# A change to a kernel

A Trainium2 kernel in raw Bass. Each change is traced through the code before it is run; then its result is given, and at the end why.

## The inputs

From the reference program:

~~~python
kernel_name = 'mk_decoder_postln_d1_seqx_r8_a3f4e9'
~~~

The reference program's inputs, by name, type and shape:

~~~text
x: float32 [4, 256, 256]
ctx_2048: float32 [4, 256, 256]
L0_attn_Wq1: float32 [256, 128]
L0_attn_Wq2: float32 [128, 512]
L0_attn_Wk1: float32 [256, 128]
L0_attn_Wk2: float32 [128, 512]
L0_attn_Wv: float32 [256, 512]
L0_attn_Wo: float32 [512, 256]
L0_attn_norm_w: float32 [512]
L0_ffn_w_gate: float32 [1024, 256]
L0_ffn_w_up: float32 [1024, 256]
L0_ffn_w_down: float32 [256, 1024]
~~~

## The kernel

This version passes the check below. Parts that the changes do not touch are left out, as marked.

~~~python
from contextlib import ExitStack
import concourse.bass as bass
from concourse import mybir
F32 = mybir.dt.float32
F32R = mybir.dt.float32r
ALU = mybir.AluOpType
ACT = mybir.ActivationFunctionType
AX_X = mybir.AxisListType.X
P = 128
B = 4
T = 256
TT = T // P
E = 256
EC = E // P
HD = 128
C = 512
CC = C // P
H = 8
D = T // H
Q = P // D
HP = H // 2
F = 1024
FC = F // P
FP = FC // 2
RMS_EPS = 1e-6
LN_EPS = 1e-5
STACK = 3 * D
WARM_UP = 5
ATT_SCALE = float(D) ** -0.5
PLAN = {
    "act.w_high": [[0.1]],
    "act.w_v": [[0.2]],
    "dve.w_low": [[-0.1]],
    "dve.w_high": [[0.3]],
    "dve.w_v": [[0.4]],
    "sp.w_low": [[-4.0]],
    "sp.w_high": [[0.1]],
    "sp.w_v": [[0.2]],
    "sp.w_o": [[0.3]],
    "pe.low": [[0.0], [60.0], [120.0], [180.0]],
    "pe.decay": [[1.0], [61.0], [121.0], [181.0]],
    "pe.value": [[2.0], [62.0], [122.0], [182.0]],
    "pe.query": [[3.0], [63.0], [123.0], [183.0]],
    "pe.squares": [[8.0], [68.0], [128.0], [188.0]],
    "pe.mixed": [[9.0], [69.0], [129.0], [189.0]],
    "pe.scores": [[12, 13, 14, 15], [72, 73, 74, 75], [132, 133, 134, 135], [192, 193, 194, 195]],
# ... lines 47 to 50 left out
    "pe.hidden": [[30.0, 31.5, 33.0, 34.5], [90.0, 91.5, 93.0, 94.5], [150.0, 151.5, 153.0, 154.5], [210.0, 211.5, 213.0, 214.5]],
    "pe.down": [[40.0], [100.0], [160.0], [220.0]],
    "act.xt": [[0.0], [60.0], [120.0], [180.0]],
    "act.low": [[0.0], [60.0], [120.0], [180.0]],
    "act.decay": [[1.0], [61.0], [121.0], [181.0]],
    "act.query": [[3.0], [63.0], [123.0], [183.0]],
    "act.outputs": [[6.0], [66.0], [126.0], [186.0]],
    "act.weights": [[12.0, 12.1, 12.2, 12.3, 12.4, 12.5]],
    "act.x1": [[11.0], [71.0], [131.0], [191.0]],
    "act.exp": [[12.6, 13.6, 14.6, 15.6], [72.6, 73.6, 74.6, 75.6], [132.6, 133.6, 134.6, 135.6], [192.6, 193.6, 194.6, 195.6]],
# ... lines 61 to 64 left out
    "act.gate": [[31.0, 32.5, 34.0, 35.5], [91.0, 92.5, 94.0, 95.5], [151.0, 152.5, 154.0, 155.5], [211.0, 212.5, 214.0, 215.5]],
    "act.g": [[32.0, 33.5, 35.0, 36.5], [92.0, 93.5, 95.0, 96.5], [152.0, 153.5, 155.0, 156.5], [212.0, 213.5, 215.0, 216.5]],
    "dve.xt": [[0.0], [60.0], [120.0], [180.0]],
    "dve.low": [[0.0], [60.0], [120.0], [180.0]],
    "dve.recur": [[4.0], [64.0], [124.0], [184.0]],
    "dve.silu": [[5.0], [65.0], [125.0], [185.0]],
    "dve.squares": [[8.0], [68.0], [128.0], [188.0]],
    "dve.mixed": [[9.0], [69.0], [129.0], [189.0]],
    "dve.norm1": [[10.0], [70.0], [130.0], [190.0]],
# ... lines 74 to 80 left out
    "dve.down": [[40.0], [100.0], [160.0], [220.0]],
    "dve.norm3": [[45.0], [105.0], [165.0], [225.0]],
    "pool.wo": [[-1.0]],
    "pool.outputs": [[6.0], [66.0], [126.0], [186.0]],
    "pool.rms": [[8.5], [68.5], [128.5], [188.5]],
    "pool.norm1": [[10.0], [70.0], [130.0], [190.0]],
    "pool.ctx": [[9.0], [69.0], [129.0], [189.0]],
# ... lines 88 to 101 left out
def in_order(engine):
    out = []
    for name, starts in PLAN.items():
        if name.split(".")[0] == engine:
            out += [(start, len(out), name.split(".")[1], b, i)
                    for b, parts in enumerate(starts) for i, start in enumerate(parts)]
    return [(name, b, i) for _, _, name, b, i in sorted(out)]
PAIR_KINDS = ("value", "decay", "query", "scores", "turn_exp", "hidden", "down")
def decoder_layer(nc, xT, x, ctx, ctxT, w1, w2, wv, wo, norm, w_ffn, out, x1_dram):
    with ExitStack() as stack:
        def sb(name, shape, dt=F32):
            return stack.enter_context(nc.sbuf_tensor(name, shape, dt))
        def sem(name):
            return stack.enter_context(nc.semaphore(name))
        def halves(name, shape):
            return sb(name + "_hi", shape, F32R), sb(name + "_lo", shape, F32R)
        w_low = halves("w_low", [P, 2, EC, HD])
# ... lines 119 to 128 left out
        xt = halves("xt", [P, 2, EC, T])
        low = halves("low", [P, 2, T])
        dec = sb("dec", [P, CC, T])
        hid = sb("hid", [P, CC, T])
        gat = sb("gat", [P, CC, T])
        mix = sb("mix", [P, CC, T])
        o = halves("o", [P, CC, T])
        ctx_raw = sb("ctx_raw", [P, TT, E])
        ctx_h = halves("ctx_h", [P, TT, E])
        x1_h = halves("x1_h", [P, TT, E])
        ctx_t = sb("ctx_t", [P, 2, EC, T])
        c_stack = sb("c_stack", [P, H, E], F32R)
        x_stack = sb("x_stack", [P, H, E], F32R)
# ... lines 142 to 144 left out
        prob = sb("prob", [P, H, EC, E])
        total = sb("total", [P, H, EC])
        inv = sb("inv", [P, H, EC])
        raw = [prob[:, 2 * s:2 * s + 2, :, :].rearrange("p h c e -> p (h c e)") for s in range(4)]
        raw += [numer[:, s, :, :].rearrange("p h e -> p (h e)") for s in range(2)]
        low_raw = raw[0][:, 0:2 * EC * HD]
        ffn_raw = [raw[s] for s in (4, 5, 0, 1, 2, 3)]
# ... lines 152 to 155 left out
        ident = sb("ident", [P, P])
        ones = sb("ones", [P, D])
        quarter = sb("quarter", [P, 1])
# ... lines 159 to 166 left out
        pair = [stack.enter_context(nc.psum_tensor(f"pair{i}", [P, 4, 256], F32)) for i in range(3)]
        single = [stack.enter_context(nc.psum_tensor(f"single{i}", [P, 512], F32)) for i in range(2)]
# ... lines 169 to 180 left out
        low_done, low_hi, low_lo = sem("low_done"), sem("low_hi"), sem("low_lo")
        value_done, decay_done, query_done = sem("value_done"), sem("decay_done"), sem("query_done")
        tan1, tan2, a_done, kv_done = sem("tan1"), sem("tan2"), sem("a_done"), sem("kv_done")
        state_done, qtan, silu_done, out_done = sem("state_done"), sem("qtan"), sem("silu_done"), sem("out_done")
        sq_done, o_hi, o_lo = sem("sq_done"), sem("o_hi"), sem("o_lo")
# ... lines 186 to 193 left out
        ctx_hi, ctx_lo, ctx_stacked = sem("ctx_hi"), sem("ctx_lo"), sem("ctx_stacked")
        x1_hi, x1_lo, x_stacked, x_moved = sem("x1_hi"), sem("x1_lo"), sem("x_stacked"), [sem(f"x_moved{b}") for b in range(B)]
        x_out = sem("x_out")
        scores_done, top_done, shift_done, exp_done = sem("scores_done"), sem("top_done"), sem("shift_done"), sem("exp_done")
        exp_turned, prob_even, prob_odd, context_done = (sem(n) for n in ("exp_turned", "prob_even", "prob_odd", "context_done"))
        inv_done, inv_turned, inv_spread, weighed = sem("inv_done"), sem("inv_turned"), sem("inv_spread"), sem("weighed")
        x_turned, x2_hi, x2_lo = sem("x_turned"), sem("x2_hi"), sem("x2_lo")
        hidden_done, gtan, gate_done, g_done = sem("hidden_done"), sem("gtan"), sem("gate_done"), sem("g_done")
        g_hi, g_lo, down_done = sem("g_hi"), sem("g_lo"), sem("down_done")
# ... lines 203 to 207 left out
        place, before = {}, {}
        for ring, kinds in ((pair, True), (single, False)):
            held = [None] * len(ring)
            n = 0
            for step in in_order("pe"):
                if (step[0] in PAIR_KINDS) == kinds:
                    place[step] = ring[n % len(ring)]
                    before[step] = held[n % len(ring)]
                    held[n % len(ring)] = step
                    n += 1
        def wait_freed(pe, step):
            if before[step] is not None:
                kind, b, i = before[step]
                for read in freed_by[kind]:
                    pe.wait_ge(read, len(PLAN["pe." + kind][b]) * b + i + 1)
        def ffn_chunk(c, first, end):
            w = (w_gate, w_gate, w_up, w_up, w_down, w_down)[c]
            k = c % 2
            if c < 4:
                return [x[:, k, first * E:end * E] for x in w]
            return [x[:, 4 * k + first:4 * k + end, :].rearrange("p k n -> p (k n)") for x in w]
# ... lines 229 to 231 left out
        def _(sp):
            out_v = out.rearrange("b (t p) e -> b p t e", p=P)
            def load_xt(b):
                sp.dma_start(xt_raw[:, b, :], xT[b]).then_inc(in_xt[b], 16)
            def load_x(b):
                if b >= 2:
                    sp.wait_ge(x_out, 16 * (b - 1))
                    sp.wait_ge(x1_lo, b - 1)
                sp.dma_start(res_i[:, b % 2, :, :].rearrange("p t e -> p (t e)"), x[b]).then_inc(in_x[b % 2], 16)
            def load_ctx(b):
                if b >= 1:
                    sp.wait_ge(ctx_lo, b)
                sp.dma_start(ctx_raw[:, :, :].rearrange("p t e -> p (t e)"), ctx[b]).then_inc(in_ctx, 16)
            def stack_rows(dst, parts, b, done):
                for n, src in enumerate(parts):
                    to = dst[n * D:(n + 1) * D, :, :].rearrange("p (j t) e -> p j (t e)", j=Q)
                    sp.dma_start(to.bitcast(F32), src[:, :, :].rearrange("p t e -> p (t e)").bitcast(F32)).then_inc(done, 16)
            def stack_ctx(b):
                sp.wait_ge(ctx_hi, b + 1)
                sp.wait_ge(ctx_lo, b + 1)
                if b >= 1:
                    sp.wait_ge(scores_done, HP * b)
                stack_rows(c_stack, (ctx_h[0], ctx_h[1], ctx_h[0]), b, ctx_stacked)
            def stack_x(b):
                sp.wait_ge(x1_hi, b + 1)
                sp.wait_ge(x1_lo, b + 1)
                if b >= 1:
                    sp.wait_ge(scores_done, HP * b)
                stack_rows(x_stack, (x1_h[0], x1_h[0], x1_h[1]), b, x_stacked)
            def move_x(b):
                sp.wait_ge(normed[0], b + 1)
                sp.dma_start(x1_dram[b], res_i[:, b % 2, :, :].rearrange("p t e -> p (t e)")).then_inc(x_out, 16)
                sp.wait_ge(x_out, 16 * (b + 1))
                sp.dma_start(res[:, b, :, :].rearrange("p t e -> p (t e)"),
                             x1_dram[b].rearrange("(d j) e -> j d e", j=Q)).then_inc(x_moved[b], 16)
# ... lines 267 to 277 left out
            def load_w_low(b):
                sp.dma_start(low_raw, w1).then_inc(in_low, 16)
            def load_w_high(b):
                sp.dma_start(raw[1], w2).then_inc(in_high, 16)
# ... lines 282 to 295 left out
        def _(pe):
            def product(dst, weights, moving, terms, last=None):
                n = 0
                for term in terms:
                    for wn, xn in ((0, 0), (0, 1), (1, 0)):
                        ins = nc.tensor.matmul(dst, weights[wn](term), moving[xn](term),
                                               start=(n == 0), stop=(n == 3 * len(terms) - 1))
                        n += 1
                return ins
            def low_proj(b, i):
                ps = place["low", b, i]
                pe.wait_ge(low_w_hi, 1)
                pe.wait_ge(low_w_lo, 1)
                pe.wait_ge(xt_hi, b + 1)
                pe.wait_ge(xt_lo, b + 1)
                for w in range(2):
                    ins = product(ps[:, w * T:(w + 1) * T], [lambda c, h=h: w_low[h][:, w, c, :] for h in (0, 1)],
                                  [lambda c, h=h: xt[h][:, b % 2, c, :] for h in (0, 1)], range(EC))
                ins.then_inc(low_done, 1)
            def value_proj(b, i):
                ps = place["value", b, i]
                pe.wait_ge(v_w_hi, 1)
                pe.wait_ge(v_w_lo, 1)
                for cc in range(CC):
                    ins = product(ps[:, cc, :], [lambda c, h=h: w_v[h][:, c, cc * P:(cc + 1) * P] for h in (0, 1)],
                                  [lambda c, h=h: xt[h][:, b % 2, c, :] for h in (0, 1)], range(EC))
                ins.then_inc(value_done, 1)
            def high_proj(kind, b, i):
                ps = place[kind, b, i]
                w, done = (0, query_done) if kind == "query" else (1, decay_done)
                pe.wait_ge(high_w_hi, 1)
                pe.wait_ge(high_w_lo, 1)
                pe.wait_ge(low_hi, b + 1)
                pe.wait_ge(low_lo, b + 1)
                for cc in range(CC):
                    ins = product(ps[:, cc, :], [lambda c, h=h: w_high[h][:, w, cc * P:(cc + 1) * P] for h in (0, 1)],
                                  [lambda c, h=h: low[h][:, w, :] for h in (0, 1)], range(1))
                ins.then_inc(done, 1)
            def squares(b, i):
                ps = place["squares", b, i]
                pe.wait_ge(const_v, 1)
                pe.wait_ge(sq_done, b + 1)
                sq = hid[:, :, :].rearrange("p c (t j d) -> p c t j d", t=TT, j=Q)
                for cc in range(CC):
                    for j in range(Q):
                        ins = nc.tensor.matmul(ps[j * D:(j + 1) * D, 0:TT * D], ones[:, :], sq[:, cc, :, j, :],
                                               start=(cc == 0), stop=(cc == CC - 1))
                ins.then_inc(squares_done, 1)
            def mixed(b, i):
                ps = place["mixed", b, i]
                pe.wait_ge(o_w_hi, 1)
                pe.wait_ge(o_w_lo, 1)
                pe.wait_ge(o_hi, b + 1)
                pe.wait_ge(o_lo, b + 1)
                for t in range(TT):
                    ins = product(ps[:, t * E:(t + 1) * E], [lambda c, h=h: o[h][:, c, t * P:(t + 1) * P] for h in (0, 1)],
                                  [lambda c, h=h: w_o[h][:, c, :] for h in (0, 1)], range(CC))
                ins.then_inc(mixed_done, 1)
            def scores(b, i):
                ps = place["scores", b, i]
                pe.wait_ge(ctx_stacked, stacks * (b + 1))
                pe.wait_ge(x_stacked, stacks * (b + 1))
                for h in range(2):
                    for c in range(EC):
# ... lines 360 to 372 left out
                ins.then_inc(exp_turned, 1)
            def inverse(b, i):
                ps = place["inverse", b, i]
                pe.wait_ge(inv_done, b + 1)
                for t in range(TT):
                    for c in range(EC):
                        for j in range(Q):
                            ins = nc.tensor.matmul(ps[j * D:(j + 1) * D, t * E + c * P:t * E + (c + 1) * P],
                                                   inv[:, TT * j + t, c:c + 1].to_broadcast([P, D]), ident[:, :],
                                                   start=True, stop=True)
                ins.then_inc(inv_turned, 1)
            def context(b, i):
                ps = place["context", b, i]
                pe.wait_ge(prob_even, HP * (b + 1))
                pe.wait_ge(prob_odd, HP * (b + 1))
                pe.wait_ge(in_ctxt[b % 2], 16 * (b // 2 + 1))
                for t in range(TT):
                    for c in range(EC):
                        for j in range(Q):
                            first = t * P + j * D
                            ins = nc.tensor.matmul(ps[j * D:(j + 1) * D, t * E:(t + 1) * E],
                                                   ctx_t[:, b % 2, c, first:first + D], prob[:, TT * j + t, c, :],
                                                   start=(c == 0), stop=(c == EC - 1))
                ins.then_inc(context_done, 1)
# ... lines 397 to 416 left out
            def down(b, i):
# ... lines 418 to 420 left out
                for chunks in (range(FC - 2), range(FC - 2, FC)):
                    ready = FP * b + (chunks[-1] + 1) // 2
                    pe.wait_ge(g_hi, ready)
                    pe.wait_ge(g_lo, ready)
                    for t in range(TT):
                        for c in chunks:
# ... lines 427 to 429 left out
                ins.then_inc(down_done, 1)
            pe.wait_ge(const_v, 1)
            for n in range(WARM_UP):
                nc.tensor.matmul(place["low", 0, 0][0:D, 0:E], ones[:, :], gat[:, 0, :], start=True, stop=True)
            do = {"low": low_proj, "value": value_proj, "squares": squares, "mixed": mixed, "scores": scores,
                  "turn_exp": turn_exp, "inverse": inverse, "context": context,
                  "turn_x": turn_x, "hidden": hidden, "down": down,
                  "decay": lambda b, i: high_proj("decay", b, i), "query": lambda b, i: high_proj("query", b, i)}
            for kind, b, i in in_order("pe"):
                wait_freed(pe, (kind, b, i))
                do[kind](b, i)
        @block.scalar
        def _(act):
            def high(hi, raw_, done):
                nc.scalar.activation(hi, raw_, ACT.Copy).then_inc(done, 1)
            def xt_high(b, i):
                s = b % 2
                act.wait_ge(in_xt[b], 16)
                if b >= 2:
                    act.wait_ge(value_done, b - 1)
                    act.wait_ge(low_done, b - 1)
                high(xt[0][:, s, :, :].rearrange("p c t -> p (c t)"), xt_raw[:, b, :], xt_hi)
            def w_high_high(b, i):
                act.wait_ge(in_high, 16)
                high(w_high[0][:, :, :].rearrange("p w n -> p (w n)"), raw[1], high_w_hi)
# ... lines 455 to 460 left out
            def x1_high(b, i):
                act.wait_ge(normed[0], b + 1)
                if b >= 1:
                    act.wait_ge(x_stacked, stacks * b)
                nc.scalar.activation(x1_h[0][:, :, :], res_i[:, b % 2, :, :], ACT.Copy).then_inc(x1_hi, 1)
            def low_high(b, i):
                ps = place["low", b, 0]
                act.wait_ge(low_done, b + 1)
                if b >= 1:
                    act.wait_ge(query_done, b)
                nc.scalar.activation(low[0][:, :, :], ps[:, :].rearrange("p (w t) -> p w t", w=2), ACT.Copy).then_inc(low_hi, 1)
            def decay(b, i):
                ps = place["decay", b, 0]
                act.wait_ge(decay_done, b + 1)
                if b >= 1:
                    act.wait_ge(state_done, CC * b)
                if b == 0:
                    act.wait_ge(const_v, 1)
                nc.scalar.activation(dec[:, :, :], ps[:, :, :], ACT.Tanh, scale=0.5).then_inc(tan1, 1)
                act.wait_ge(tan1, b + 1)
                nc.scalar.activation(dec[:, :, :], dec[:, :, :], ACT.Tanh, bias=quarter[:, 0:1], scale=0.25).then_inc(tan2, 1)
            def query(b, i):
                ps = place["query", b, 0]
                act.wait_ge(query_done, b + 1)
                if b >= 1:
                    act.wait_ge(out_done, b)
                nc.scalar.activation(gat[:, :, :], ps[:, :, :], ACT.Tanh, scale=0.5).then_inc(qtan, 1)
            def outputs(b, i):
                act.wait_ge(out_done, b + 1)
                nc.scalar.activation(hid[:, :, :], mix[:, :, :], ACT.Square).then_inc(sq_done, 1)
                if b >= 1:
                    act.wait_ge(mixed_done, b)
                nc.scalar.activation(o[0][:, :, :], mix[:, :, :], ACT.Copy).then_inc(o_hi, 1)
            def exp(b, i):
                n = HP * b + i
                act.wait_ge(shift_done, n + 1)
                if n < 2:
                    act.wait_ge(ffn_w_lo, 2 * (n + 1))
                if n >= 2:
                    act.wait_ge(exp_turned, n - 1)
                if b >= 1:
                    act.wait_ge(inv_done, b)
                for h in range(2):
                    for c in range(EC):
                        ins = nc.scalar.activation(numer[:, n % 2, 2 * h + c, :], place["scores", b, i][:, 2 * h + c, :], ACT.Exp,
                                                   bias=shift[:, 2 * i + h, c:c + 1], scale=ATT_SCALE,
                                                   accum_out=total[:, 2 * i + h, c:c + 1])
                ins.then_inc(exp_done, 1)
# ... lines 509 to 547 left out
        def _(dve):
# ... lines 549 to 551 left out
            def rest(halves_, pattern, raw_, done):
                hi, lo = (x.rearrange(pattern) for x in halves_)
                nc.vector.tensor_tensor(lo, raw_, hi, ALU.subtract).then_inc(done, 1)
# ... lines 555 to 568 left out
                rest([x[:, :, :] for x in w_v], "p c n -> p (c n)", raw[2], v_w_lo)
            def low_rest(b, i):
                ps = place["low", b, 0]
                dve.wait_ge(low_hi, b + 1)
                nc.vector.tensor_tensor(low[1][:, :, :], ps[:, :].rearrange("p (w t) -> p w t", w=2), low[0][:, :, :],
                                        ALU.subtract).then_inc(low_lo, 1)
            def recur(b, i):
                dve.wait_ge(tan2, b + 1)
                nc.vector.tensor_scalar(dec[:, :, :], dec[:, :, :], 0.5, 0.5, ALU.mult, ALU.add).then_inc(a_done, 1)
                dve.wait_ge(a_done, b + 1)
                if b >= 1:
                    dve.wait_ge(squares_done, b)
                dve.wait_ge(value_done, b + 1)
                nc.vector.scalar_tensor_tensor(out=hid[:, :, :], in0=dec[:, :, :], scalar=1.0, in1=place["value", b, 0][:, :, :],
                                               op0=ALU.subtract, op1=ALU.mult).then_inc(kv_done, 1)
                dve.wait_ge(kv_done, b + 1)
                for cc in range(CC):
                    nc.vector.tensor_tensor_scan(hid[:, cc, :], dec[:, cc, :], hid[:, cc, :], 0.0, ALU.mult,
                                                 ALU.subtract).then_inc(state_done, 1)
            def silu(b, i):
                dve.wait_ge(qtan, b + 1)
                nc.vector.scalar_tensor_tensor(out=gat[:, :, :], in0=gat[:, :, :], scalar=1.0, in1=place["query", b, 0][:, :, :],
                                               op0=ALU.add, op1=ALU.mult).then_inc(silu_done, 1)
                dve.wait_ge(silu_done, b + 1)
                dve.wait_ge(state_done, CC * (b + 1))
                if b >= 1:
                    dve.wait_ge(sq_done, b)
                    dve.wait_ge(o_hi, b)
                    dve.wait_ge(o_lo, b)
                for cc in range(CC):
                    ins = nc.vector.tensor_tensor(mix[:, cc, :].rearrange("p (t d j) -> p t j d", t=TT, j=Q),
                                                  gat[:, cc, :].rearrange("p (t j d) -> p t j d", t=TT, j=Q),
                                                  hid[:, cc, :].rearrange("p (t j d) -> p t j d", t=TT, j=Q), ALU.mult)
                ins.then_inc(out_done, 1)
            def turn_squares(b, i):
                dve.wait_ge(squares_done, b + 1)
                if b >= 1:
                    dve.wait_ge(ms_done, b)
                nc.vector.transpose(sq_t[:, :, :].rearrange("p t d -> p (t d)"), place["squares", b, 0][:, 0:TT * 32]).then_inc(sq_turned, 1)
            def norm_stats(n, b, tile):
                if b >= 1:
# ... lines 610 to 647 left out
                nc.vector.tensor_reduce(tops, place["scores", b, i][:, :, :], AX_X, ALU.max).then_inc(top_done, 1)
# ... lines 649 to 651 left out
            def keep_turned(b, i):
# ... lines 653 to 655 left out
                if b >= 1:
                    dve.wait_ge(context_done, b)
                nc.vector.tensor_copy(prob[:, 2 * i + 1, :, :], place["turn_exp", b, i][:, 2:4, :]).then_inc(prob_odd, 1)
            def invert(b, i):
                dve.wait_ge(exp_done, HP * (b + 1))
                if b >= 1:
                    dve.wait_ge(inv_turned, b)
                nc.vector.reciprocal(inv[:, :, :], total[:, :, :]).then_inc(inv_done, 1)
            def weigh(b, i):
                dve.wait_ge(context_done, b + 1)
                dve.wait_ge(inv_spread, b + 1)
                nc.vector.tensor_tensor(inv_b[:, :, :], place["context", b, 0][:, :].rearrange("p (t e) -> p t e", t=TT),
                                        inv_b[:, :, :], ALU.mult).then_inc(weighed, 1)
                dve.wait_ge(weighed, b + 1)
                dve.wait_ge(x_moved[b], 16)
                nc.vector.tensor_tensor(res[:, b, :, :], res[:, b, :, :], inv_b[:, :, :], ALU.add).then_inc(added[1], 1)
                dve.wait_ge(added[1], b + 1)
                norm_stats(1, b, res[:, b, :, :])
# ... lines 674 to 691 left out
                nc.vector.scalar_tensor_tensor(out=res[:, b, :, :], in0=place["down", b, 0][:, 0:2 * TT:2, :], scalar=0.5,
                                               in1=res[:, b, :, :], op0=ALU.mult, op1=ALU.add).then_inc(added[2], 1)
# ... lines 694 to 703 left out
        def _(pool):
# ... lines 705 to 712 left out
            def split_ctx(b):
                pool.wait_ge(in_ctx, 16 * (b + 1))
                if b >= 1:
                    pool.wait_ge(ctx_stacked, stacks * b)
                same(ctx_h[0][:, :, :], ctx_raw[:, :, :]).then_inc(ctx_hi, 1)
                pool.wait_ge(ctx_hi, b + 1)
                nc.gpsimd.tensor_tensor(ctx_h[1][:, :, :], ctx_raw[:, :, :], ctx_h[0][:, :, :], ALU.subtract).then_inc(ctx_lo, 1)
            def split_wo():
                pool.wait_ge(in_norm, 16)
                pool.wait_ge(in_o, 16)
                ro = raw[3].rearrange("p (c n) -> p c n", c=CC)
                for c in range(CC):
                    nc.gpsimd.tensor_scalar(ro[:, c, :], ro[:, c, :], normw[:, c:c + 1], 1.0, ALU.mult, ALU.mult).then_inc(o_scaled, 1)
                pool.wait_ge(o_scaled, CC)
                same(w_o[0][:, :, :], ro).then_inc(o_w_hi, 1)
                pool.wait_ge(o_w_hi, 1)
                nc.gpsimd.tensor_tensor(w_o[1][:, :, :], ro, w_o[0][:, :, :], ALU.subtract).then_inc(o_w_lo, 1)
            def ffn_rest(b, i):
                pool.wait_ge(ffn_w_hi, i // 2 + 1)
                first = 2 * (i % 2)
                hi, lo = ffn_chunk(i // 2, first, first + 2)
                nc.gpsimd.tensor_tensor(lo, ffn_raw[i // 2][:, first * E:(first + 2) * E], hi, ALU.subtract).then_inc(ffn_w_lo, 1)
            def outputs(b, i):
                pool.wait_ge(o_hi, b + 1)
                if b >= 1:
                    pool.wait_ge(mixed_done, b)
                nc.gpsimd.tensor_tensor(o[1][:, :, :], mix[:, :, :], o[0][:, :, :], ALU.subtract).then_inc(o_lo, 1)
            def inv_root(out, var, factor, eps, ve_, done_ve, done, b):
                nc.gpsimd.tensor_scalar(ve_, var, factor, eps, ALU.mult, ALU.add).then_inc(done_ve, 1)
                pool.wait_ge(done_ve, b + 1)
                nc.gpsimd.tensor_tensor(out, ve_, power[:, :], ALU.pow).then_inc(done, 1)
            def rms_root(b, i):
                pool.wait_ge(sq_turned, b + 1)
                if b >= 1:
                    pool.wait_ge(added[0], b)
                inv_root(rms[:, :], sq_t[:, :, 0], 1.0 / C, 4 * RMS_EPS, ms[:, :], ms_done, rms_done, b)
            def norm_root(n, b):
                pool.wait_ge(mv_done[n], TT * (b + 1))
                if b >= 1:
                    pool.wait_ge(normed[n], b)
                inv_root(rstd[:, n, :], mv[:, n, :, 1], 1.0, LN_EPS, ve[:, n, :], ve_done[n], rstd_done[n], b)
            def g_rest(b, i):
                n = FP * b + i
                pool.wait_ge(g_hi, n + 1)
                nc.gpsimd.tensor_tensor(g[1][:, 2 * i:2 * i + 2, :], gu[:, n % 2, :].rearrange("p (k t) -> p k t", k=2),
                                        g[0][:, 2 * i:2 * i + 2, :], ALU.subtract).then_inc(g_lo, 1)
            do = {"outputs": outputs, "rms": rms_root, "norm1": lambda b, i: norm_root(0, b),
                  "norm2": lambda b, i: norm_root(1, b), "norm3": lambda b, i: norm_root(2, b), "g": g_rest,
                  "weights": ffn_rest, "wo": lambda b, i: split_wo(), "ctx": lambda b, i: split_ctx(b)}
            for kind, b, i in in_order("pool"):
                do[kind](b, i)
def kernel(x, ctx_2048, L0_attn_Wq1, L0_attn_Wq2, L0_attn_Wk1, L0_attn_Wk2, L0_attn_Wv, L0_attn_Wo,
           L0_attn_norm_w, L0_ffn_w_gate, L0_ffn_w_up, L0_ffn_w_down):
    import concourse.bacc as bacc
    import numpy as np
    from concourse.bass_utils import run_bass_kernel_spmd
    def rows(w):
        return w.reshape(-1, P, w.shape[-1]).transpose(1, 0, 2).reshape(P, -1)
    def channels(z):
        return z.transpose(0, 2, 1).reshape(B, EC, P, T).transpose(0, 2, 1, 3).reshape(B, P, EC * T)
    def interleaved(z):
        return z.reshape(B, TT, Q, D, E).transpose(0, 3, 2, 1, 4).reshape(B, P, TT * E)
    x, c = np.asarray(x), np.asarray(ctx_2048)
    wq1, wk1, wq2, wk2, wv, wo, norm_w, gate, up, down = (np.asarray(w) for w in (
        L0_attn_Wq1, L0_attn_Wk1, L0_attn_Wq2, L0_attn_Wk2, L0_attn_Wv, L0_attn_Wo, L0_attn_norm_w,
        L0_ffn_w_gate, L0_ffn_w_up, L0_ffn_w_down))
    arrays = {
        "xT": channels(x),
        "x": interleaved(x),
        "ctx": interleaved(c),
        "ctxT": channels(c),
        "w1": np.concatenate([rows(wq1), rows(wk1)], axis=1),
        "w2": np.concatenate([wq2, wk2], axis=1),
        "wv": rows(wv),
        "wo": rows(wo),
        "norm": norm_w.reshape(CC, P).T,
        "w_ffn": np.concatenate([rows(gate.T), rows(up.T), rows(down.T)], axis=1).reshape(P, 6, 1024),
    }
    arrays = {k: np.ascontiguousarray(v) for k, v in arrays.items()}
    nc = bacc.Bacc("TRN2", target_bir_lowering=False, num_devices=1)
    args = [nc.dram_tensor(k, v.shape, F32, kind="ExternalInput").ap() for k, v in arrays.items()]
    out = nc.dram_tensor("out", (B, T, E), F32, kind="ExternalOutput").ap()
    x1_dram = nc.dram_tensor("x1_dram", (B, P, TT * E), F32, kind="Internal").ap()
    decoder_layer(nc, *args, out, x1_dram)
    r = run_bass_kernel_spmd(nc, [arrays], core_ids=[0])
    return r.results[0]["out"]
~~~

## The check

Each version is built for the chip and then run in the instruction-level simulator with its race detector on. The run must end, and the outputs must be finite and agree with the reference within bounds. A version can fail by a data race, a semaphore race, a deadlock, NaN or inf, wrong values, a read of memory that it has not written, or a refusal by the build. The simulator fills memory that was never written with NaN and refuses most reads of bytes that still belong to an earlier tile. The race detector takes semaphore waits and drains, with what follows from them, as order. Queue order serves between TensorE's matmuls and transposes, except in the row-tile case below; on another engine it does not order a compute instruction's write after an earlier compute instruction's read, whatever the distance. It also counts as data races, when nothing orders them, two engines on one PSUM bank and 32-partition quadrant, reads included; two matmuls from different row tiles of one tiling mode into one bank and quadrant; and two Pool instructions in which different Q7 cores both read or both write the same 16 partitions, the cores being counted from each operand's start partition. A wait on an engine's compute instruction covers its earlier compute instructions. Most reads of SBUF or PSUM bytes last written under another tensor's name are refused, padding included.

## Change 1, to the kernel above

~~~diff
--- before.py
+++ after.py
@@ -28,6 +28,7 @@
 WARM_UP = 5
 ATT_SCALE = float(D) ** -0.5
 PLAN = {
+    "pool.widen": [[20.3], [80.3], [140.3], [200.3]],
     "act.w_high": [[0.1]],
     "act.w_v": [[0.2]],
     "dve.w_low": [[-0.1]],
@@ -37,10 +38,10 @@
     "sp.w_high": [[0.1]],
     "sp.w_v": [[0.2]],
     "sp.w_o": [[0.3]],
-    "pe.low": [[0.0], [60.0], [120.0], [180.0]],
-    "pe.decay": [[1.0], [61.0], [121.0], [181.0]],
-    "pe.value": [[2.0], [62.0], [122.0], [182.0]],
-    "pe.query": [[3.0], [63.0], [123.0], [183.0]],
+    "pe.low": [[0.0, 0.01], [60.0, 60.01], [120.0, 120.01], [180.0, 180.01]],
+    "pe.decay": [[1.0, 1.01], [61.0, 61.01], [121.0, 121.01], [181.0, 181.01]],
+    "pe.value": [[2.0, 2.01], [62.0, 62.01], [122.0, 122.01], [182.0, 182.01]],
+    "pe.query": [[3.0, 3.01], [63.0, 63.01], [123.0, 123.01], [183.0, 183.01]],
     "pe.squares": [[8.0], [68.0], [128.0], [188.0]],
     "pe.mixed": [[9.0], [69.0], [129.0], [189.0]],
     "pe.scores": [[12, 13, 14, 15], [72, 73, 74, 75], [132, 133, 134, 135], [192, 193, 194, 195]],
@@ -51,10 +52,10 @@
     "pe.hidden": [[30.0, 31.5, 33.0, 34.5], [90.0, 91.5, 93.0, 94.5], [150.0, 151.5, 153.0, 154.5], [210.0, 211.5, 213.0, 214.5]],
     "pe.down": [[40.0], [100.0], [160.0], [220.0]],
     "act.xt": [[0.0], [60.0], [120.0], [180.0]],
-    "act.low": [[0.0], [60.0], [120.0], [180.0]],
-    "act.decay": [[1.0], [61.0], [121.0], [181.0]],
-    "act.query": [[3.0], [63.0], [123.0], [183.0]],
-    "act.outputs": [[6.0], [66.0], [126.0], [186.0]],
+    "act.low": [[0.0, 0.01], [60.0, 60.01], [120.0, 120.01], [180.0, 180.01]],
+    "act.decay": [[1.0, 1.01], [61.0, 61.01], [121.0, 121.01], [181.0, 181.01]],
+    "act.query": [[3.0, 3.01], [63.0, 63.01], [123.0, 123.01], [183.0, 183.01]],
+    "act.outputs": [[6.0, 6.01], [66.0, 66.01], [126.0, 126.01], [186.0, 186.01]],
     "act.weights": [[12.0, 12.1, 12.2, 12.3, 12.4, 12.5]],
     "act.x1": [[11.0], [71.0], [131.0], [191.0]],
     "act.exp": [[12.6, 13.6, 14.6, 15.6], [72.6, 73.6, 74.6, 75.6], [132.6, 133.6, 134.6, 135.6], [192.6, 193.6, 194.6, 195.6]],
@@ -65,9 +66,9 @@
     "act.gate": [[31.0, 32.5, 34.0, 35.5], [91.0, 92.5, 94.0, 95.5], [151.0, 152.5, 154.0, 155.5], [211.0, 212.5, 214.0, 215.5]],
     "act.g": [[32.0, 33.5, 35.0, 36.5], [92.0, 93.5, 95.0, 96.5], [152.0, 153.5, 155.0, 156.5], [212.0, 213.5, 215.0, 216.5]],
     "dve.xt": [[0.0], [60.0], [120.0], [180.0]],
-    "dve.low": [[0.0], [60.0], [120.0], [180.0]],
-    "dve.recur": [[4.0], [64.0], [124.0], [184.0]],
-    "dve.silu": [[5.0], [65.0], [125.0], [185.0]],
+    "dve.low": [[0.0, 0.01], [60.0, 60.01], [120.0, 120.01], [180.0, 180.01]],
+    "dve.recur": [[4.0, 4.01], [64.0, 64.01], [124.0, 124.01], [184.0, 184.01]],
+    "dve.silu": [[5.0, 5.01], [65.0, 65.01], [125.0, 125.01], [185.0, 185.01]],
     "dve.squares": [[8.0], [68.0], [128.0], [188.0]],
     "dve.mixed": [[9.0], [69.0], [129.0], [189.0]],
     "dve.norm1": [[10.0], [70.0], [130.0], [190.0]],
@@ -81,7 +82,7 @@
     "dve.down": [[40.0], [100.0], [160.0], [220.0]],
     "dve.norm3": [[45.0], [105.0], [165.0], [225.0]],
     "pool.wo": [[-1.0]],
-    "pool.outputs": [[6.0], [66.0], [126.0], [186.0]],
+    "pool.outputs": [[6.0, 6.01], [66.0, 66.01], [126.0, 126.01], [186.0, 186.01]],
     "pool.rms": [[8.5], [68.5], [128.5], [188.5]],
     "pool.norm1": [[10.0], [70.0], [130.0], [190.0]],
     "pool.ctx": [[9.0], [69.0], [129.0], [189.0]],
@@ -107,6 +108,9 @@
                     for b, parts in enumerate(starts) for i, start in enumerate(parts)]
     return [(name, b, i) for _, _, name, b, i in sorted(out)]
 PAIR_KINDS = ("value", "decay", "query", "scores", "turn_exp", "hidden", "down")
+HALVED = ("low", "value", "decay", "query")
+def half(i):
+    return range(i * CC // 2, (i + 1) * CC // 2)
 def decoder_layer(nc, xT, x, ctx, ctxT, w1, w2, wv, wo, norm, w_ffn, out, x1_dram):
     with ExitStack() as stack:
         def sb(name, shape, dt=F32):
@@ -145,6 +149,7 @@
         prob = sb("prob", [P, H, EC, E])
         total = sb("total", [P, H, EC])
         inv = sb("inv", [P, H, EC])
+        inv_wide = sb("inv_wide", [P, TT, EC, Q, D])
         raw = [prob[:, 2 * s:2 * s + 2, :, :].rearrange("p h c e -> p (h c e)") for s in range(4)]
         raw += [numer[:, s, :, :].rearrange("p h e -> p (h e)") for s in range(2)]
         low_raw = raw[0][:, 0:2 * EC * HD]
@@ -196,7 +201,7 @@
         x_out = sem("x_out")
         scores_done, top_done, shift_done, exp_done = sem("scores_done"), sem("top_done"), sem("shift_done"), sem("exp_done")
         exp_turned, prob_even, prob_odd, context_done = (sem(n) for n in ("exp_turned", "prob_even", "prob_odd", "context_done"))
-        inv_done, inv_turned, inv_spread, weighed = sem("inv_done"), sem("inv_turned"), sem("inv_spread"), sem("weighed")
+        inv_widened, inv_done, inv_turned, inv_spread, weighed = sem("inv_widened"), sem("inv_done"), sem("inv_turned"), sem("inv_spread"), sem("weighed")
         x_turned, x2_hi, x2_lo = sem("x_turned"), sem("x2_hi"), sem("x2_lo")
         hidden_done, gtan, gate_done, g_done = sem("hidden_done"), sem("gtan"), sem("gate_done"), sem("g_done")
         g_hi, g_lo, down_done = sem("g_hi"), sem("g_lo"), sem("down_done")
@@ -210,7 +215,9 @@
             held = [None] * len(ring)
             n = 0
             for step in in_order("pe"):
-                if (step[0] in PAIR_KINDS) == kinds:
+                if step[0] in HALVED and step[2] > 0:
+                    before[step] = None
+                elif (step[0] in PAIR_KINDS) == kinds:
                     place[step] = ring[n % len(ring)]
                     before[step] = held[n % len(ring)]
                     held[n % len(ring)] = step
@@ -218,6 +225,8 @@
         def wait_freed(pe, step):
             if before[step] is not None:
                 kind, b, i = before[step]
+                if kind in HALVED:
+                    i = 1
                 for read in freed_by[kind]:
                     pe.wait_ge(read, len(PLAN["pe." + kind][b]) * b + i + 1)
         def ffn_chunk(c, first, end):
@@ -242,22 +251,21 @@
                 if b >= 1:
                     sp.wait_ge(ctx_lo, b)
                 sp.dma_start(ctx_raw[:, :, :].rearrange("p t e -> p (t e)"), ctx[b]).then_inc(in_ctx, 16)
-            def stack_rows(dst, parts, b, done):
-                for n, src in enumerate(parts):
+            def stack_rows(dst, parts, done):
+                for n, src, ready in parts:
+                    sp.wait_ge(*ready)
                     to = dst[n * D:(n + 1) * D, :, :].rearrange("p (j t) e -> p j (t e)", j=Q)
                     sp.dma_start(to.bitcast(F32), src[:, :, :].rearrange("p t e -> p (t e)").bitcast(F32)).then_inc(done, 16)
             def stack_ctx(b):
-                sp.wait_ge(ctx_hi, b + 1)
-                sp.wait_ge(ctx_lo, b + 1)
                 if b >= 1:
                     sp.wait_ge(scores_done, HP * b)
-                stack_rows(c_stack, (ctx_h[0], ctx_h[1], ctx_h[0]), b, ctx_stacked)
+                hi, lo = (ctx_hi, b + 1), (ctx_lo, b + 1)
+                stack_rows(c_stack, ((0, ctx_h[0], hi), (2, ctx_h[0], hi), (1, ctx_h[1], lo)), ctx_stacked)
             def stack_x(b):
-                sp.wait_ge(x1_hi, b + 1)
-                sp.wait_ge(x1_lo, b + 1)
                 if b >= 1:
                     sp.wait_ge(scores_done, HP * b)
-                stack_rows(x_stack, (x1_h[0], x1_h[0], x1_h[1]), b, x_stacked)
+                hi, lo = (x1_hi, b + 1), (x1_lo, b + 1)
+                stack_rows(x_stack, ((0, x1_h[0], hi), (1, x1_h[0], hi), (2, x1_h[1], lo)), x_stacked)
             def move_x(b):
                 sp.wait_ge(normed[0], b + 1)
                 sp.dma_start(x1_dram[b], res_i[:, b % 2, :, :].rearrange("p t e -> p (t e)")).then_inc(x_out, 16)
@@ -303,40 +311,39 @@
                         n += 1
                 return ins
             def low_proj(b, i):
-                ps = place["low", b, i]
+                ps = place["low", b, 0]
+                w = 1 - i
                 pe.wait_ge(low_w_hi, 1)
                 pe.wait_ge(low_w_lo, 1)
                 pe.wait_ge(xt_hi, b + 1)
                 pe.wait_ge(xt_lo, b + 1)
-                for w in range(2):
-                    ins = product(ps[:, w * T:(w + 1) * T], [lambda c, h=h: w_low[h][:, w, c, :] for h in (0, 1)],
-                                  [lambda c, h=h: xt[h][:, b % 2, c, :] for h in (0, 1)], range(EC))
-                ins.then_inc(low_done, 1)
+                product(ps[:, w * T:(w + 1) * T], [lambda c, h=h: w_low[h][:, w, c, :] for h in (0, 1)],
+                        [lambda c, h=h: xt[h][:, b % 2, c, :] for h in (0, 1)], range(EC)).then_inc(low_done, 1)
             def value_proj(b, i):
-                ps = place["value", b, i]
+                ps = place["value", b, 0]
                 pe.wait_ge(v_w_hi, 1)
                 pe.wait_ge(v_w_lo, 1)
-                for cc in range(CC):
+                for cc in half(i):
                     ins = product(ps[:, cc, :], [lambda c, h=h: w_v[h][:, c, cc * P:(cc + 1) * P] for h in (0, 1)],
                                   [lambda c, h=h: xt[h][:, b % 2, c, :] for h in (0, 1)], range(EC))
                 ins.then_inc(value_done, 1)
             def high_proj(kind, b, i):
-                ps = place[kind, b, i]
+                ps = place[kind, b, 0]
                 w, done = (0, query_done) if kind == "query" else (1, decay_done)
                 pe.wait_ge(high_w_hi, 1)
                 pe.wait_ge(high_w_lo, 1)
-                pe.wait_ge(low_hi, b + 1)
-                pe.wait_ge(low_lo, b + 1)
-                for cc in range(CC):
+                pe.wait_ge(low_hi, 2 * b + 2 - w)
+                pe.wait_ge(low_lo, 2 * b + 2 - w)
+                for cc in half(i):
                     ins = product(ps[:, cc, :], [lambda c, h=h: w_high[h][:, w, cc * P:(cc + 1) * P] for h in (0, 1)],
                                   [lambda c, h=h: low[h][:, w, :] for h in (0, 1)], range(1))
                 ins.then_inc(done, 1)
             def squares(b, i):
                 ps = place["squares", b, i]
                 pe.wait_ge(const_v, 1)
-                pe.wait_ge(sq_done, b + 1)
                 sq = hid[:, :, :].rearrange("p c (t j d) -> p c t j d", t=TT, j=Q)
                 for cc in range(CC):
+                    pe.wait_ge(sq_done, 2 * b + 1 + cc // 2)
                     for j in range(Q):
                         ins = nc.tensor.matmul(ps[j * D:(j + 1) * D, 0:TT * D], ones[:, :], sq[:, cc, :, j, :],
                                                start=(cc == 0), stop=(cc == CC - 1))
@@ -345,8 +352,8 @@
                 ps = place["mixed", b, i]
                 pe.wait_ge(o_w_hi, 1)
                 pe.wait_ge(o_w_lo, 1)
-                pe.wait_ge(o_hi, b + 1)
-                pe.wait_ge(o_lo, b + 1)
+                pe.wait_ge(o_hi, 2 * (b + 1))
+                pe.wait_ge(o_lo, 2 * (b + 1))
                 for t in range(TT):
                     ins = product(ps[:, t * E:(t + 1) * E], [lambda c, h=h: o[h][:, c, t * P:(t + 1) * P] for h in (0, 1)],
                                   [lambda c, h=h: w_o[h][:, c, :] for h in (0, 1)], range(CC))
@@ -373,13 +380,11 @@
                 ins.then_inc(exp_turned, 1)
             def inverse(b, i):
                 ps = place["inverse", b, i]
-                pe.wait_ge(inv_done, b + 1)
+                pe.wait_ge(inv_widened, b + 1)
                 for t in range(TT):
                     for c in range(EC):
-                        for j in range(Q):
-                            ins = nc.tensor.matmul(ps[j * D:(j + 1) * D, t * E + c * P:t * E + (c + 1) * P],
-                                                   inv[:, TT * j + t, c:c + 1].to_broadcast([P, D]), ident[:, :],
-                                                   start=True, stop=True)
+                        ins = nc.tensor.transpose(ps[:, t * E + c * P:t * E + (c + 1) * P],
+                                                  inv_wide[:, t, c, :, :].rearrange("p j d -> p (j d)"), ident[:, :])
                 ins.then_inc(inv_turned, 1)
             def context(b, i):
                 ps = place["context", b, i]
@@ -446,8 +451,8 @@
                 s = b % 2
                 act.wait_ge(in_xt[b], 16)
                 if b >= 2:
-                    act.wait_ge(value_done, b - 1)
-                    act.wait_ge(low_done, b - 1)
+                    act.wait_ge(value_done, 2 * (b - 1))
+                    act.wait_ge(low_done, 2 * (b - 1))
                 high(xt[0][:, s, :, :].rearrange("p c t -> p (c t)"), xt_raw[:, b, :], xt_hi)
             def w_high_high(b, i):
                 act.wait_ge(in_high, 16)
@@ -465,32 +470,36 @@
                 nc.scalar.activation(x1_h[0][:, :, :], res_i[:, b % 2, :, :], ACT.Copy).then_inc(x1_hi, 1)
             def low_high(b, i):
                 ps = place["low", b, 0]
-                act.wait_ge(low_done, b + 1)
-                if b >= 1:
-                    act.wait_ge(query_done, b)
-                nc.scalar.activation(low[0][:, :, :], ps[:, :].rearrange("p (w t) -> p w t", w=2), ACT.Copy).then_inc(low_hi, 1)
+                w = 1 - i
+                act.wait_ge(low_done, 2 * b + i + 1)
+                if b >= 1:
+                    act.wait_ge((decay_done, query_done)[i], 2 * b)
+                nc.scalar.activation(low[0][:, w, :], ps[:, w * T:(w + 1) * T], ACT.Copy).then_inc(low_hi, 1)
             def decay(b, i):
                 ps = place["decay", b, 0]
-                act.wait_ge(decay_done, b + 1)
-                if b >= 1:
-                    act.wait_ge(state_done, CC * b)
+                cs = slice(half(i)[0], half(i)[-1] + 1)
+                act.wait_ge(decay_done, 2 * b + i + 1)
+                if b >= 1:
+                    act.wait_ge(state_done, CC * (b - 1) + CC // 2 * (i + 1))
                 if b == 0:
                     act.wait_ge(const_v, 1)
-                nc.scalar.activation(dec[:, :, :], ps[:, :, :], ACT.Tanh, scale=0.5).then_inc(tan1, 1)
-                act.wait_ge(tan1, b + 1)
-                nc.scalar.activation(dec[:, :, :], dec[:, :, :], ACT.Tanh, bias=quarter[:, 0:1], scale=0.25).then_inc(tan2, 1)
+                nc.scalar.activation(dec[:, cs, :], ps[:, cs, :], ACT.Tanh, scale=0.5).then_inc(tan1, 1)
+                act.wait_ge(tan1, 2 * b + i + 1)
+                nc.scalar.activation(dec[:, cs, :], dec[:, cs, :], ACT.Tanh, bias=quarter[:, 0:1], scale=0.25).then_inc(tan2, 1)
             def query(b, i):
                 ps = place["query", b, 0]
-                act.wait_ge(query_done, b + 1)
-                if b >= 1:
-                    act.wait_ge(out_done, b)
-                nc.scalar.activation(gat[:, :, :], ps[:, :, :], ACT.Tanh, scale=0.5).then_inc(qtan, 1)
+                cs = slice(half(i)[0], half(i)[-1] + 1)
+                act.wait_ge(query_done, 2 * b + i + 1)
+                if b >= 1:
+                    act.wait_ge(out_done, 2 * b - 1 + i)
+                nc.scalar.activation(gat[:, cs, :], ps[:, cs, :], ACT.Tanh, scale=0.5).then_inc(qtan, 1)
             def outputs(b, i):
-                act.wait_ge(out_done, b + 1)
-                nc.scalar.activation(hid[:, :, :], mix[:, :, :], ACT.Square).then_inc(sq_done, 1)
+                cs = slice(half(i)[0], half(i)[-1] + 1)
+                act.wait_ge(out_done, 2 * b + i + 1)
+                nc.scalar.activation(hid[:, cs, :], mix[:, cs, :], ACT.Square).then_inc(sq_done, 1)
                 if b >= 1:
                     act.wait_ge(mixed_done, b)
-                nc.scalar.activation(o[0][:, :, :], mix[:, :, :], ACT.Copy).then_inc(o_hi, 1)
+                nc.scalar.activation(o[0][:, cs, :], mix[:, cs, :], ACT.Copy).then_inc(o_hi, 1)
             def exp(b, i):
                 n = HP * b + i
                 act.wait_ge(shift_done, n + 1)
@@ -569,33 +578,38 @@
                 rest([x[:, :, :] for x in w_v], "p c n -> p (c n)", raw[2], v_w_lo)
             def low_rest(b, i):
                 ps = place["low", b, 0]
-                dve.wait_ge(low_hi, b + 1)
-                nc.vector.tensor_tensor(low[1][:, :, :], ps[:, :].rearrange("p (w t) -> p w t", w=2), low[0][:, :, :],
+                w = 1 - i
+                dve.wait_ge(low_hi, 2 * b + i + 1)
+                nc.vector.tensor_tensor(low[1][:, w, :], ps[:, w * T:(w + 1) * T], low[0][:, w, :],
                                         ALU.subtract).then_inc(low_lo, 1)
             def recur(b, i):
-                dve.wait_ge(tan2, b + 1)
-                nc.vector.tensor_scalar(dec[:, :, :], dec[:, :, :], 0.5, 0.5, ALU.mult, ALU.add).then_inc(a_done, 1)
-                dve.wait_ge(a_done, b + 1)
+                cs = slice(half(i)[0], half(i)[-1] + 1)
+                n = 2 * b + i
+                dve.wait_ge(tan2, n + 1)
+                nc.vector.tensor_scalar(dec[:, cs, :], dec[:, cs, :], 0.5, 0.5, ALU.mult, ALU.add).then_inc(a_done, 1)
+                dve.wait_ge(a_done, n + 1)
                 if b >= 1:
                     dve.wait_ge(squares_done, b)
-                dve.wait_ge(value_done, b + 1)
-                nc.vector.scalar_tensor_tensor(out=hid[:, :, :], in0=dec[:, :, :], scalar=1.0, in1=place["value", b, 0][:, :, :],
+                dve.wait_ge(value_done, n + 1)
+                nc.vector.scalar_tensor_tensor(out=hid[:, cs, :], in0=dec[:, cs, :], scalar=1.0, in1=place["value", b, 0][:, cs, :],
                                                op0=ALU.subtract, op1=ALU.mult).then_inc(kv_done, 1)
-                dve.wait_ge(kv_done, b + 1)
-                for cc in range(CC):
+                dve.wait_ge(kv_done, n + 1)
+                for cc in half(i):
                     nc.vector.tensor_tensor_scan(hid[:, cc, :], dec[:, cc, :], hid[:, cc, :], 0.0, ALU.mult,
                                                  ALU.subtract).then_inc(state_done, 1)
             def silu(b, i):
-                dve.wait_ge(qtan, b + 1)
-                nc.vector.scalar_tensor_tensor(out=gat[:, :, :], in0=gat[:, :, :], scalar=1.0, in1=place["query", b, 0][:, :, :],
+                cs = slice(half(i)[0], half(i)[-1] + 1)
+                n = 2 * b + i
+                dve.wait_ge(qtan, n + 1)
+                nc.vector.scalar_tensor_tensor(out=gat[:, cs, :], in0=gat[:, cs, :], scalar=1.0, in1=place["query", b, 0][:, cs, :],
                                                op0=ALU.add, op1=ALU.mult).then_inc(silu_done, 1)
-                dve.wait_ge(silu_done, b + 1)
-                dve.wait_ge(state_done, CC * (b + 1))
-                if b >= 1:
-                    dve.wait_ge(sq_done, b)
-                    dve.wait_ge(o_hi, b)
-                    dve.wait_ge(o_lo, b)
-                for cc in range(CC):
+                dve.wait_ge(silu_done, n + 1)
+                dve.wait_ge(state_done, CC * b + CC // 2 * (i + 1))
+                if b >= 1:
+                    dve.wait_ge(sq_done, n - 1)
+                    dve.wait_ge(o_hi, n - 1)
+                    dve.wait_ge(o_lo, n - 1)
+                for cc in half(i):
                     ins = nc.vector.tensor_tensor(mix[:, cc, :].rearrange("p (t d j) -> p t j d", t=TT, j=Q),
                                                   gat[:, cc, :].rearrange("p (t j d) -> p t j d", t=TT, j=Q),
                                                   hid[:, cc, :].rearrange("p (t j d) -> p t j d", t=TT, j=Q), ALU.mult)
@@ -659,7 +673,7 @@
             def invert(b, i):
                 dve.wait_ge(exp_done, HP * (b + 1))
                 if b >= 1:
-                    dve.wait_ge(inv_turned, b)
+                    dve.wait_ge(inv_widened, b)
                 nc.vector.reciprocal(inv[:, :, :], total[:, :, :]).then_inc(inv_done, 1)
             def weigh(b, i):
                 dve.wait_ge(context_done, b + 1)
@@ -733,10 +747,18 @@
                 hi, lo = ffn_chunk(i // 2, first, first + 2)
                 nc.gpsimd.tensor_tensor(lo, ffn_raw[i // 2][:, first * E:(first + 2) * E], hi, ALU.subtract).then_inc(ffn_w_lo, 1)
             def outputs(b, i):
-                pool.wait_ge(o_hi, b + 1)
+                cs = slice(half(i)[0], half(i)[-1] + 1)
+                pool.wait_ge(o_hi, 2 * b + i + 1)
                 if b >= 1:
                     pool.wait_ge(mixed_done, b)
-                nc.gpsimd.tensor_tensor(o[1][:, :, :], mix[:, :, :], o[0][:, :, :], ALU.subtract).then_inc(o_lo, 1)
+                nc.gpsimd.tensor_tensor(o[1][:, cs, :], mix[:, cs, :], o[0][:, cs, :], ALU.subtract).then_inc(o_lo, 1)
+            def widen(b, i):
+                pool.wait_ge(inv_done, b + 1)
+                if b >= 1:
+                    pool.wait_ge(inv_turned, b)
+                nc.gpsimd.tensor_scalar(inv_wide[:, :, :, :, :],
+                                        inv[:, :, :].rearrange("p (j t) c -> p t c j", t=TT).unsqueeze(4)
+                                        .to_broadcast([P, TT, EC, Q, D]), 1.0, 0.0, ALU.mult, ALU.add).then_inc(inv_widened, 1)
             def inv_root(out, var, factor, eps, ve_, done_ve, done, b):
                 nc.gpsimd.tensor_scalar(ve_, var, factor, eps, ALU.mult, ALU.add).then_inc(done_ve, 1)
                 pool.wait_ge(done_ve, b + 1)
@@ -758,7 +780,7 @@
                                         g[0][:, 2 * i:2 * i + 2, :], ALU.subtract).then_inc(g_lo, 1)
             do = {"outputs": outputs, "rms": rms_root, "norm1": lambda b, i: norm_root(0, b),
                   "norm2": lambda b, i: norm_root(1, b), "norm3": lambda b, i: norm_root(2, b), "g": g_rest,
-                  "weights": ffn_rest, "wo": lambda b, i: split_wo(), "ctx": lambda b, i: split_ctx(b)}
+                  "weights": ffn_rest, "wo": lambda b, i: split_wo(), "widen": widen, "ctx": lambda b, i: split_ctx(b)}
             for kind, b, i in in_order("pool"):
                 do[kind](b, i)
 def kernel(x, ctx_2048, L0_attn_Wq1, L0_attn_Wq2, L0_attn_Wk1, L0_attn_Wk2, L0_attn_Wv, L0_attn_Wo,
~~~

### Trace

1. Hunks in order.
- PLAN: adds `pool.widen`; low, decay, value, query on PE and their ACT, DVE and Pool followers get two parts (x.0, x.01).
- `HALVED`, `half(i)`: channel ranges. New SBUF `inv_wide`, new semaphore `inv_widened`.
- Ring assignment: parts with i > 0 take no slot. `wait_freed` sets i to 1 for halved kinds.
- `stack_rows`: a wait per part; the hi copies go before the lo copy.
- PE: `low_proj` writes one w per part; `value_proj` and `high_proj` write two cc per part; `squares` and `mixed` get new counts; `inverse` becomes four transposes of `inv_wide`.
- ACT: `xt_high` counts; `low_high`, `decay`, `query`, `outputs` by halves.
- DVE: `low_rest`, `recur`, `silu` by halves; `invert` waits on `inv_widened`.
- Pool: `outputs` by halves; new `widen`.

2. Ranges: `range(i * CC // 2, (i + 1) * CC // 2)` with CC = 4 gives 0,1 for i=0 and 2,3 for i=1. `cs` is 0:2, then 2:4. All four channels are covered once.

3. PSUM geometry. `pair` tensors are [P, 4, 256] fp32 = 4096 bytes, two banks; `single` tensors are [P, 512] fp32 = 2048 bytes, one bank. Total is 3*4096 + 2*2048 = 16384, all eight banks. In a pair, cc 0,1 lie in one bank and cc 2,3 in the next. So PE writing half 1 of value, decay or query while ACT or DVE reads half 0 touches another bank. That split is sound.

4. Does the same hold for low? "low" is absent from `PAIR_KINDS`, so `place["low", b, 0]` is a `single`: one bank. `low_proj` for i=0 has w=1 and writes columns 256:512; for i=1, w=0, it writes columns 0:256 of the same 2 KiB bank. Both cover all 128 partitions, so all four quadrants.

5. First trip, b=0. PE order is low(0,0), low(0,1), then decay(0,0). low(0,0) issues six matmuls (EC=2, three terms each), and the last increments `low_done` to 1. Next comes low(0,1): `before[step] = None`, so `wait_freed` does nothing, and its waits are `low_w_hi` 1, `low_w_lo` 1, `xt_hi` 1, `xt_lo` 1, all already met. It begins at once.
ACT `low_high(0, 0)` does `act.wait_ge(low_done, 2 * b + i + 1)`, which is 1, then reads `ps[:, 256:512]`. Nothing makes low(0,1) wait for that read, since PE first waits on `low_hi` in decay. Nothing makes the read wait for low(0,1) either, since that takes `low_done` 2. A TensorE write and a ScalarE read of one bank and quadrants are unordered. Disjoint columns do not help: the Trainium skill's PSUM page says a collision is judged by bank and quadrant, different addresses included.

6. Could another wait hide an order? ACT's earlier step, `xt_high`, depends on xt only; it does not wait on the second low part. `low_done` has only the two increments per b, and value 1 means the first alone. b=1: PE low(1,1) again has no wait beyond `xt_hi`/`xt_lo` 2, and ACT waits `low_done` 3 plus `decay_done` 2, which concerns the previous batch. The same holds at b=3 with `low_done` 7. The overlap exists in each batch.

7. A second pair of accesses in that bank: DVE `low_rest(b, 0)` waits `low_hi` 2b+1 and reads columns 256:512; ACT `low_high(b, 1)` waits `low_done` 2b+2 and, for b ≥ 1, `query_done` 2b, then reads columns 0:256. Neither waits for the other, and DVE `low_rest(b,0)` is equally unordered with PE's low(b,1). Read against read on one bank counts too. Before the change, one `low_done` after both w and one whole-tile `low_hi` before the DVE read put all three in sequence.

8. Does the second group's start flag harm the first group's numbers? The first matmul of low(b,1) clears bits over the bank, but low(b,0) is already complete and data is kept. Values would be right if the timing were.

9. Slot reuse: for halved kinds `len(PLAN[...][b]) * b + i + 1` = 2b+2, which needs both halves read. `freed_by` lines are left out; the printed readers (`low_lo`, `kv_done`, `tan1`, `silu_done` and so on) now increment twice per batch, consistent with it. No deadlock shows.

10. Recurrence counts. `decay` at b=1: `state_done` 4*0+2 = 2 for i=0, 4 for i=1; scans increment four times per batch, so the old `dec` half has been read. `silu` i=0: `state_done` 4b+2, and `sq_done`, `o_hi`, `o_lo` 2b-1 free the first half of `mix`. `query` waits `out_done` 2b-1+i, matching `gat` halves. `low_high` overwrites w=1 after `decay_done` 2b and w=0 after `query_done` 2b. In `high_proj`, w=1 waits 2b+1 and w=0 waits 2b+2: correct halves.

11. `squares`: cc 0,1 wait `sq_done` 2b+1, cc 2,3 wait 2b+2. ACT writes `hid` half 1 while PE reads half 0, disjoint bytes. `recur` still waits `squares_done` b before overwriting `hid`. `mixed` waits 2(b+1) on both halves of `o`.

12. `xt_high` at b=2 waits 2 on `value_done` and `low_done`, both halves of batch 0; that releases slot 0 properly.

13. Stack DMAs: rows 0 and 2 of `c_stack` get hi and row 1 gets lo, as before; `x_stack` has hi, hi, lo. The lo source is read only after `ctx_lo` or `x1_lo`; totals per batch stay three DMAs.

14. `widen`: Pool reads SBUF `inv` after `inv_done` b+1 and writes SBUF `inv_wide` after `inv_turned` b. Input steps are t 2, c 1, j 4, d 0, four free dimensions with matching output shape, and t,c can merge; this fits the 4-D layout. `inv[:, TT * j + t, c]` matches "(j t)". The transpose gives out[j*32+d, n] = inv[n, 2j+t, c], the old value. `invert` waits `inv_widened` b before overwriting, and PE waits `inv_widened` b+1 before reading. `inv_wide` adds 2*2*4*32*4 = 2048 bytes; the full SBUF total cannot be formed from the printed allocations.

15. Left out (`split_xt`, `scores`, `down` and others): not judged. Weighing: the low bank overlap is in printed lines, occurs from batch 0, and does not depend on timing for a detector that looks for order. The weight waits do not separate the parts either, being met before part 0. No earlier certain fault shows. The forecast is a data race on the `single` bank holding low: PE's `low_proj(0, 1)` against ACT's `low_high(0, 0)`, with DVE's read as a further partner.

Verdict before the run: it fails with a data race (chance of passing: 4 in 100).

### Result

The version failed with a data race.

~~~text
PsumBankConflict: PSUM bank conflict (core 0): Activation READ(single0) and the earlier PE WRITE(single0) both use PSUM bank 6, partitions 0-31, and nothing orders them: the earlier instruction is PE instruction #17 and engine Activation is only synchronized with PE instructions through #11.
Prior Instruction I-198 :  PE Matmult out=[dt.float32@single0_set:[[512, 128], [1, 256]]] in=[dt.float32r@xt_hi_set+256:[[1024, 128], [1, 256]], dt.float32r@w_low_lo_set+128:[[512, 128], [1, 128]]] start_tensor_calc=False stop_tensor_calc=True tile_size=(128, 128) tile_position=(0, 0)  update:S[low_done]++1
Current Instruction I-1829 : ACT Activation wait:S[low_done]>=1 out=[dt.float32r@low_hi_set+256:[[512, 128], [1, 256]]] in=[dt.float32@single0_set+256:[[512, 128], [1, 256]], 0, 1, 0] func=ActivationFunctionType.Copy  update:S[low_hi]++1
~~~

## Trying a fix

Step 5 found it, step 7 its partners: PE instruction #17 ends `low_proj(0, 1)` in bank 6, while Activation, synchronized only through #11 by `low_done` 1, runs `low_high(0, 0)`. Part 1 must start after `low_rest(b, 0)`; one PE wait on `low_lo` orders every pair.

~~~diff
--- before.py
+++ after.py
@@ -314,4 +314,6 @@
                 ps = place["low", b, 0]
                 w = 1 - i
+                if i >= 1:
+                    pe.wait_ge(low_lo, 2 * b + i)
                 pe.wait_ge(low_w_hi, 1)
                 pe.wait_ge(low_w_lo, 1)
~~~

Count 2b+1 of `low_lo` follows ACT's and DVE's part 0 reads, so PE's part 1 comes after both, and `low_high(b, 1)` follows it through `low_done` 2b+2. The next `low_lo` increment follows this wait. The cycle risk is small, since `decay` on PE needs the same count. The value, decay and query halves lie in separate banks. Unprinted lines and the late `widen` path, which the first fault may have hidden, leave some doubt. Chance of passing: 85 in 100.

The patched version passed the check.

The run confirms that the added `low_lo` wait removes the conflict and that nothing behind it fails the check; the patched version was not run on a chip. The patch cures the fault. It gives up the overlap of `low_proj(b, 1)` with the reads of part 0, and keeps the other halves split. Another place to mend, by the printed lines and not run, is ACT's `low_high`: part 0 waiting `low_done` 2b+2, and part 1 waiting `low_lo` 2b+1.

## Why change 1 failed

The deciding rule is in the Trainium skill's PSUM page: two engines conflict by bank and quadrant, whatever the columns. In the first kernel one `low_done` increment, after both halves, kept ACT's read behind all of PE's writes.

A run on a chip would be harmed if the two overlapped. The same page measured TensorE writes against ScalarE reads at disjoint columns, giving a collision error and mostly wrong read data. This kernel on a chip: not run.

The trace in hindsight. The forecast before the first run was right. Steps 4 and 5 decided it, and both hold.

Step 7's further pairs, DVE `low_rest(b, 0)` against ACT `low_high(b, 1)` and against PE's `low_proj(b, 1)`, are not in the message. The patched version orders both, since PE's second part waits for DVE's read of the first.

Step 9 rested partly on the left-out `freed_by`. The pass settles, for the checker, that doubt, the `widen` operand and the SBUF space.

To carry over. When a PSUM result is split so that a reader starts on the first part while TensorE writes the second, compute each part's bank from the tensor's byte size. Where two engines access parts that share a 2 KiB bank and a 32-partition quadrant, they need an order between them even at disjoint columns, two reads included.
